# A change to a kernel

A Trainium2 kernel in raw Bass. Each change is traced through the code before it is run; then its result is given, and at the end why.

## The inputs

From the reference program:

~~~python
kernel_name = 'mk_hybrid_d1_jaxref_r8_847b2b'
~~~

The reference program's inputs, by name, type and shape:

~~~text
L0_attn_a_x: float32 [1, 1024, 256]
L0_attn_a_qkv_w: float32 [768, 256]
L0_attn_a_qkv_norm_w: float32 [256]
L0_attn_a_proj_w: float32 [256, 256]
L0_attn_a_proj_norm_w: float32 [256]
L0_attn_a_norm_w: float32 [256]
L0_attn_a_s: float32 [16]
L0_attn_b_wq: float32 [256, 256]
L0_attn_b_wk: float32 [256, 256]
L0_attn_b_wv: float32 [256, 256]
L0_attn_b_wo: float32 [256, 256]
L0_attn_b_fq1_w: float32 [16, 16]
L0_attn_b_fq1_b: float32 [16]
L0_attn_b_fq2_w: float32 [16, 16]
L0_attn_b_fq2_b: float32 [16]
L0_attn_b_fk1_w: float32 [16, 16]
L0_attn_b_fk1_b: float32 [16]
L0_attn_b_fk2_w: float32 [16, 16]
L0_attn_b_fk2_b: float32 [16]
L0_attn_b_norm_w: float32 [16]
L0_ffn_router_w: float32 [256, 8]
L0_ffn_router_b: float32 [8]
L0_ffn_expert_w: float32 [8, 256, 256]
L0_ffn_expert_b: float32 [8, 256]
L0_ffn_out_w: float32 [256, 256]
L0_ffn_out_b: float32 [256]
~~~

## The kernel

This version passes the check below. Parts that the changes do not touch are left out, as marked.

~~~python
from contextlib import ExitStack
import numpy as np
import concourse.bass as bass
from concourse import mybir
F32 = mybir.dt.float32
F32R = mybir.dt.float32r
U32 = mybir.dt.uint32
ALU = mybir.AluOpType
ACT = mybir.ActivationFunctionType
AX = mybir.AxisListType
P = 128
T = 1024
D = 256
KH = D // P
HEADS = 16
DH = D // HEADS
NT = T // P
E = 8
GROUPS = E * D // 512
SLOTS = HEADS
EPS32 = float(np.finfo(np.float32).eps)
LN_EPS = 1e-5
NORM_EPS = 1e-6
HEAD_EPS = 1e-5
QK_SCALE = DH ** -0.5
C_ID, C_ONE, C_CAUSAL, C_DIFF, C_BLOCK, C_TT, C_PAIR, C_IOTA, C_EVEN, C_ODD, C_SECOND, C_REV, C_END = (
    0, 128, 256, 384, 512, 640, 768, 896, 904, 905, 906, 907, 908)
S_DECAY, S_HNORM, S_ROUTER, S_S, S_END = 0, 2, 3, 19, 35
R_QKVN, R_NORM, R_PROJN, R_B1, R_B2, R_OUTB, R_RB, R_END = (
    0, 256, 512, 768, 1280, 1792, 2048, 2056)
def head_of(j, i):
    return 8 * (i // 2) + 2 * j + i % 2
def build(nc, x, cst, small, rows, wqkv, wproj, bdiag, wq, wk, wv, wo, wexp, bexp, wout, out):
    with ExitStack() as ctx:
        def sb(name, shape, dt=F32):
            return ctx.enter_context(nc.sbuf_tensor(name, shape, dt))
        def sem(name):
            return ctx.enter_context(nc.semaphore(name))
        def psum(name, shape):
            return ctx.enter_context(nc.psum_tensor(name, shape, F32))
        S = psum("S", [P, 4 * 512])
        TA = psum("TA", [P, 512])
        TF = psum("TF", [P, 512])
        EX = psum("EX", [P, 2, 512])
# ... lines 45 to 107 left out
        z2 = sb("z2", [P, D])
        sq = sb("sq", [P, D])
        sq2 = sb("sq2", [P, D])
        sums = sb("sums", [P, 2])
        u1 = sb("u1", [P, 1])
        u2 = sb("u2", [P, HEADS])
        r2 = sb("r2", [P, HEADS])
        r2m = sb("r2m", [P, 1])
# ... lines 116 to 151 left out
        at_st, at_mv, at_u, at_rs, at_h, at_hT, at_hi, at_lo = (
            sem("at_st"), sem("at_mv"), sem("at_u"), sem("at_rs"), sem("at_h"), sem("at_hT"), sem("at_hi"), sem("at_lo"))
        at_proj, at_projv, at_f, at_qk, at_v, at_turned, at_qT, at_kT, at_ql, at_kl = (
            sem("at_proj"), sem("at_projv"), sem("at_f"), sem("at_qk"), sem("at_v"), sem("at_turned"), sem("at_qT"), sem("at_kT"),
            sem("at_ql"), sem("at_kl"))
        at_sc, at_p, at_kv, at_ocopy, at_o, at_state, at_sbd = sem("at_sc"), sem("at_p"), sem("at_kv"), sem("at_ocopy"), sem("at_o"), sem("at_state"), sem("at_sbd")
        at_sq, at_z1, at_u1, at_u2, at_r2, at_z2, at_zT, at_zhi, at_zlo, at_y, at_x = (
            sem("at_sq"), sem("at_z1"), sem("at_u1"), sem("at_u2"), sem("at_r2"), sem("at_z2"), sem("at_zT"),
            sem("at_zhi"), sem("at_zlo"), sem("at_y"), sem("at_x"))
        f_st, f_mv, f_u, f_rs, f_xn, f_xr, f_T, f_hi, f_lo, f_lg = (
# ... lines 162 to 172 left out
        G_STEPS = 8
        def since(eng, s, n):
            if not isinstance(n, int) or n > 0:
                eng.wait_ge(s, n)
        def steps(eng, step, between):
            step(0, "a", None, "a", False, False)
            between()
            step(1, "a", "a", "a", True, False)
            with eng.Fori(2, NT - 1) as n:
                step(n, "a", "a", "a", True, True)
            step(NT - 1, "a", "a", "b", True, True)
            step(NT, "b", "a", "b", True, True)
            with eng.Fori(NT + 1, 2 * NT - 1) as n:
                step(n, "b", "b", "b", True, True)
            step(2 * NT - 1, "b", "b", None, True, True)
            step(2 * NT, None, "b", None, True, True)
            step(2 * NT + 1, None, None, None, False, True)
        block = ctx.enter_context(nc.Block())
        @block.sync
# ... lines 192 to 212 left out
        def _(pool):
# ... lines 214 to 220 left out
            def start(kind, n):
                since(pool, at_v, n)
                since(pool, at_u, n + 1)
                if kind == "a":
                    pool.tensor_tensor(rs_a[:], var_a[:], mhalf[:, 0:1], ALU.pow).then_inc(s_pow, 1)
                    pool.wait_ge(s_pow, n + 1)
                    pool.tensor_tensor(rs_a[:], rs_a[:], wmean[:, 0:1], ALU.mult).then_inc(at_rs, 1)
                else:
                    pool.tensor_tensor(rs_a[:], var_a[:], mhalf[:, 0:1], ALU.pow).then_inc(at_rs, 1)
            def decayed_k(n):
                since(pool, at_qk, 2 * n + 2)
                pool.tensor_tensor(kl[:].rearrange("p (h d) -> p h d", d=DH),
                                   qk[:, D:2 * D].rearrange("p (h d) -> p h d", d=DH),
                                   lam_k[:].unsqueeze(2).to_broadcast([P, HEADS, DH]), ALU.mult).then_inc(at_kl, 1)
            def decayed_q(n):
                since(pool, at_qT, n + 1)
                pool.tensor_tensor(qTl[:], qT[:], lam_q[:], ALU.mult).then_inc(at_ql, 1)
            def products(n):
                since(pool, at_f, n - NT + 1)
                pool.tensor_tensor(qk[:, 0:D], f1[:, 0:D], f2[:, 0:D], ALU.mult).then_inc(at_qk, 1)
            def norms(kind, n):
                if kind == "a":
                    since(pool, at_u2, n + 1)
                    pool.tensor_tensor(r2[:, 0:1], u2[:, 0:1], mhalf[:, 0:1], ALU.pow).then_inc(s_pow2, 1)
                    pool.wait_ge(s_pow2, n + 1)
                    pool.tensor_tensor(r2m[:], r2[:, 0:1], wmean[:, 1:2], ALU.mult).then_inc(at_r2, 1)
                else:
                    since(pool, at_u2, n + 1)
                    pool.tensor_tensor(r2[:], u2[:], mhalf[:], ALU.pow).then_inc(at_r2, 1)
            def own_heads(kind, n):
                since(pool, at_state, n + 1)
                state, sbd = (state_a, sbd_a) if kind == "a" else (state_b, sbd_b)
                pool.tensor_tensor(sbd[:], state[:], c[:, C_BLOCK:C_BLOCK + P].unsqueeze(1).to_broadcast([P, KH, P]),
                                   ALU.mult).then_inc(at_sbd, 1)
            def root_x(n):
                since(pool, f_u, n + 1)
                pool.tensor_tensor(rs_f[:], var_f[:], mhalf[:, 0:1], ALU.pow).then_inc(f_rs, 1)
            def biased_x(u):
                since(pool, f_x, u)
                pool.tensor_tensor(xr[:], xc[:], rw[:, R_OUTB:R_OUTB + D], ALU.add).then_inc(f_xr, 1)
            def step(n, kind, last, front, mix, tail):
                if front:
                    start(front, n + 1)
                if last:
                    root_x(n - 1)
                if kind:
                    own_heads(kind, n)
                if front == "a":
                    decayed_k(n + 1)
                if front == "b":
                    products(n + 1)
                if kind:
                    norms(kind, n)
                if front == "a":
                    decayed_q(n + 1)
                if mix:
                    biased_x(n - 1)
            def between():
                pool.wait_ge(ld_rows, 16)
                pool.wait_ge(s_ehi, 1)
                pool.tensor_tensor(we_lo[:, 1, :], we_f[:, 1, :], we_hi[:, 1, :].bitcast(F32),
                                   ALU.subtract).then_inc(s_elo, 1)
# ... lines 283 to 294 left out
        def _(act):
# ... lines 296 to 310 left out
            def second_ternary():
                act.wait_ge(s_mean, 2)
                act.activation(tern2, wproj_f[:].rearrange("p k n -> p (k n)"), ACT.Copy,
                               scale=wscale[:, 1:2]).then_inc(s_scaled, 1)
            def hi_h(n):
                since(act, at_hT, n + 1)
                act.activation(h_hi[:], S[:, 0:D], ACT.Copy).then_inc(at_hi, 1)
            def hi_x(u):
                since(act, f_T, u + 1)
                act.activation(x_hi[:], TF[:, D:2 * D], ACT.Copy).then_inc(f_hi, 1)
            def evac_qk(kind, n):
                since(act, at_rs, n + 1)
                if kind == "a":
                    since(act, at_proj, n + 1)
                    act.activation(qk[:, 0:D], S[:, 0:D], ACT.Copy, scale=rs_a[:, 0:1]).then_inc(at_qk, 1)
                    act.activation(qk[:, D:2 * D], S[:, D:2 * D], ACT.Copy, scale=rs_a[:, 0:1]).then_inc(at_qk, 1)
            def evac_v(kind, n):
                v0 = 2 * D if kind == "a" else 4 * D
                since(act, at_projv, n + 1)
                act.activation(v[:], S[:, v0:v0 + D], ACT.Copy, scale=rs_a[:, 0:1]).then_inc(at_v, 1)
            def evac_qT(n):
                since(act, at_turned, 2 * n + 1)
                act.activation(qT[:], S[:, 1536:1536 + D].rearrange("p (k t) -> p k t", k=KH), ACT.Copy).then_inc(at_qT, 1)
            def squares(kind, n):
                since(act, at_o, n + 1)
                if kind == "a":
                    act.activation(o_sb[:], TA[:, 0:D], ACT.Copy).then_inc(at_ocopy, 1)
                    since(act, at_ocopy, n + 1)
                    act.activation(sq[:], o_sb[:], ACT.Square, accum_out=sums[:, 0:1]).then_inc(at_sq, 1)
                    since(act, at_z1, n + 1)
                    act.activation(sq2[:], z1[:], ACT.Square, accum_out=sums[:, 1:2]).then_inc(s_sq2, 1)
                else:
                    act.activation(sq[:], TA[:, 0:D], ACT.Square).then_inc(at_sq, 1)
            def hi_z(n):
                since(act, at_zT, n + 1)
                act.activation(z_hi[:], TA[:, 0:D], ACT.Copy).then_inc(at_zhi, 1)
            def tanh(u):
                since(act, f_d, u + 1)
                act.activation(th[:], dl[:], ACT.Tanh, scale=0.5).then_inc(f_th, 1)
            def gelu(u, g):
                since(act, f_ex, GROUPS * u + g + 1)
                act.activation(hb[:, g, :], EX[:, g % 2, :], ACT.Gelu_apprx_tanh).then_inc(f_gelu, 1)
            def hi_a(u):
                since(act, f_aT, u + 1)
                act.activation(a_hi[:], TF[:, 0:D], ACT.Copy).then_inc(f_ahi, 1)
            def step(n, kind, last, front, mix, tail):
                if tail:
                    gelu(n - 2, 2)
                if mix:
                    hi_x(n - 1)
                if front:
                    hi_h(n + 1)
                if tail:
                    gelu(n - 2, 3)
                if front:
                    evac_qk(front, n + 1)
                if mix:
                    tanh(n - 1)
                    gelu(n - 1, 0)
                if tail:
                    hi_a(n - 2)
                if kind:
                    squares(kind, n)
                if front:
                    evac_v(front, n + 1)
                if mix:
                    gelu(n - 1, 1)
                if front:
                    evac_qT(n + 1)
                if kind:
                    hi_z(n)
            def between():
                act.activation(wr_hi[:], sm[:, S_ROUTER:S_ROUTER + KH * E].rearrange("p (k e) -> p k e", k=KH), ACT.Copy)
                act.activation(pair[:], c[:, C_PAIR:C_PAIR + P], ACT.Copy)
                act.wait_ge(ld_be, 16)
                act.wait_ge(s_fill, 1)
                act.activation(be[0:2, :], be_f[:], ACT.Copy).then_inc(s_be, 1)
                act.wait_ge(ld_wout, 16)
                act.activation(wout_hi[:], wout_f[:], ACT.Copy)
                act.wait_ge(ld_b, 16 * 5)
                act.activation(wb_hi[:, :, 4 * D:5 * D], wv_f[:], ACT.Copy)
                act.wait_ge(s_fold, 1)
                act.activation(wb_hi[:, :, 0:4 * D], S[:].rearrange("p (k n) -> p k n", k=KH), ACT.Copy)
                act.wait_ge(s_wos, 1)
                act.activation(wo_hi[:], wo_s[:], ACT.Copy).then_inc(s_bhi, 1)
            act.wait_ge(ld_wproj, 16)
            second_ternary()
            hi_h(0)
            evac_qk("a", 0)
            evac_v("a", 0)
            evac_qT(0)
            act.wait_ge(ld_e, 16)
            act.activation(we_hi[:], we_f[:], ACT.Copy).then_inc(s_ehi, 1)
            steps(act, step, between)
        @block.tensor
        def _(pe):
            pe.wait_ge(ld_c, 16)
            for m in range(2):
                pe.wait_ge(s_abs, m + 1)
                pe.matmul((TA, TF)[m][:, 0:1], c[:, C_ONE:C_ONE + P], absum[:, m:m + 1], start=True, stop=True).then_inc(s_sum, 1)
            def turn_h(n):
                since(pe, at_h, n + 1)
                since(pe, at_p, 2 * n - 1)
                for k in range(KH):
                    last = pe.transpose(S[:, P * k:P * k + P], hn[:, P * k:P * k + P], ident)
                last.then_inc(at_hT, 1)
            def project(kind, n, part):
                if part == "qk":
                    since(pe, at_hi, n + 1)
                    since(pe, at_lo, n + 1)
                w_hi, w_lo, width = (wqkv_t, None, 3 * D) if kind == "a" else (wb_hi, wb_lo, 5 * D)
                passes = [(h_hi, w_hi), (h_lo, w_hi)] + ([(h_hi, w_lo)] if w_lo is not None else [])
                n0, n1, done = (0, width - D, at_proj) if part == "qk" else (width - D, width, at_projv)
                for k in range(KH):
                    for i, (h, w) in enumerate(passes):
                        for c0 in range(n0, n1, 512):
                            c1 = min(c0 + 512, n1)
                            last = pe.matmul(S[:, c0:c1], h[:, P * k:P * k + P], w[:, k, c0:c1],
                                             start=(k == 0 and i == 0), stop=(k == KH - 1 and i == len(passes) - 1))
                last.then_inc(done, 1)
            def turn_qk(n):
                since(pe, at_qk, 2 * n + 2)
                for base, m in ((1536, 0), (0, 1)):
                    for f in range(KH):
                        last = pe.transpose(S[:, base + P * f:base + P * f + P],
                                            qk[:, D * m + P * f:D * m + P * f + P], ident)
                    last.then_inc(at_turned, 1)
            def scores(n, half, u=None):
                if half == 0:
                    since(pe, at_qT, n + 1)
                    since(pe, at_kT, n + 1)
                    since(pe, at_v, n + 1)
                for m in range(8):
                    i, j = m // 2, 2 * half + m % 2
                    rows_j = slice(32 * j, 32 * j + 32)
                    last = pe.matmul(S[:, 512 * j + P * i:512 * j + P * i + P], kT[rows_j, i % 2, i // 2, :],
                                     qT[rows_j, i // 2, :], start=True, stop=True)
                    if m == 7:
                        last.then_inc(at_sc, 1)
                    elif u is not None:
                        expert(u, 2 + half, m)
            def state_products(kind, n):
                since(pe, at_x, n)
                since(pe, at_sbd, n + 1)
                q, sbd = (qT, sbd_b) if kind == "b" else (qTl, sbd_a)
                if kind == "a":
                    since(pe, at_ql, n + 1)
                    since(pe, at_kl, n + 1)
                for f in range(KH):
                    pe.matmul(TA[:, P * f:P * f + P], q[:, f, :], sbd[:, f, :], start=(f == 0), stop=False,
                              skip_group_check=True)
                for f in range(KH):
                    lhs = qk[:, D + P * f:D + P * f + P] if kind == "b" else kl[:, P * f:P * f + P]
                    last = pe.matmul(TA[:, D + P * f:D + P * f + P], lhs, v[:, P * f:P * f + P], start=False, stop=True,
                                     skip_group_check=True)
                last.then_inc(at_kv, 1)
            def heads(n, half, u=None):
                if half == 0:
                    since(pe, at_state, n + 1)
                since(pe, at_p, 2 * n + 1 + half)
                for m in range(8):
                    j, i = 2 * half + m // 4, m % 4
                    h = head_of(j, i)
                    last = pe.matmul(TA[:, DH * h:DH * h + DH], pr[:, 4 * j + i, :], v[:, DH * h:DH * h + DH],
                                     start=False, stop=True, skip_group_check=True)
                    if m < 7 and u is not None:
                        expert(u, half, m)
                if half == 1:
                    last.then_inc(at_o, 1)
            def turn_z(n):
                since(pe, at_z2, n + 1)
                for k in range(KH):
                    last = pe.transpose(TA[:, P * k:P * k + P], z2[:, P * k:P * k + P], ident)
                last.then_inc(at_zT, 1)
            def project_out(kind, n):
                since(pe, at_zhi, n + 1)
                since(pe, at_zlo, n + 1)
                w_hi, w_lo = (wproj_t, None) if kind == "a" else (wo_hi, wo_lo)
                passes = [(z_hi, w_hi), (z_lo, w_hi)] + ([(z_hi, w_lo)] if w_lo is not None else [])
                for k in range(KH):
                    for i, (z, w) in enumerate(passes):
                        last = pe.matmul(TA[:, D:2 * D], z[:, P * k:P * k + P], w[:, k, :],
                                         start=(k == 0 and i == 0), stop=(k == KH - 1 and i == len(passes) - 1))
                last.then_inc(at_y, 1)
            def turn_x(u):
                since(pe, f_xn, u + 1)
                for k in range(KH):
                    last = pe.transpose(TF[:, D + P * k:D + P * k + P], xn[:, P * k:P * k + P], ident)
                last.then_inc(f_T, 1)
            def router(u):
                since(pe, f_hi, u + 1)
                since(pe, f_lo, u + 1)
                for k in range(KH):
                    for i, (h, w) in enumerate(((x_hi, wr_hi), (x_hi, wr_lo), (x_lo, wr_hi))):
                        last = pe.matmul(TF[:, D:D + E], h[:, P * k:P * k + P], w[:, k, :],
                                         start=(k == 0 and i == 0), stop=(k == KH - 1 and i == 2))
                last.then_inc(f_lg, 1)
            def expert(u, g, m):
                cols = slice(512 * g, 512 * g + 512)
                if m == 0:
                    since(pe, f_gelu, GROUPS * u + g - 1)
                    pe.matmul(EX[:, g % 2, :], pair[:], be[:, cols], start=True, stop=False)
                else:
                    k, i = (m - 1) // 3, (m - 1) % 3
                    h, w = ((x_hi, we_hi), (x_hi, we_lo), (x_lo, we_hi))[i]
                    last = pe.matmul(EX[:, g % 2, :], h[:, P * k:P * k + P], w[:, k, cols],
                                     start=False, stop=(m == 6))
                    if m == 6:
                        last.then_inc(f_ex, 1)
            def experts(u, g):
                for m in range(7):
                    expert(u, g, m)
            def turn_a(u, last_tile):
                since(pe, f_acc, E * u + E)
                if not last_tile:
                    since(pe, f_g, G_STEPS * (u + 1) + 1)
                for k in range(KH):
                    last = pe.transpose(TF[:, P * k:P * k + P], acc[:, 1, P * k:P * k + P], ident)
                last.then_inc(f_aT, 1)
            def mix_out(u):
                since(pe, f_ahi, u + 1)
                since(pe, f_alo, u + 1)
                for k in range(KH):
                    for i, (h, w) in enumerate(((a_hi, wout_hi), (a_hi, wout_lo), (a_lo, wout_hi))):
                        last = pe.matmul(TF[:, 0:D], h[:, P * k:P * k + P], w[:, k, :],
                                         start=(k == 0 and i == 0), stop=(k == KH - 1 and i == 2))
                last.then_inc(f_y, 1)
            def step(n, kind, last, front, mix, tail):
                if kind:
                    scores(n, 0, n - 2 if tail else None)
                elif tail:
                    experts(n - 2, 2)
                if last:
                    project_out(last, n - 1)
                if kind:
                    scores(n, 1, n - 2 if tail else None)
                elif tail:
                    experts(n - 2, 3)
                if mix:
                    turn_x(n - 1)
                if front:
                    turn_h(n + 1)
                if kind:
                    state_products(kind, n)
                if front:
                    project(front, n + 1, "qk")
                if mix:
                    router(n - 1)
                if kind:
                    heads(n, 0, n - 1 if mix else None)
                elif mix:
                    experts(n - 1, 0)
                if tail:
                    turn_a(n - 2, not mix)
                if kind:
                    heads(n, 1, n - 1 if mix else None)
                elif mix:
                    experts(n - 1, 1)
                if front:
                    project(front, n + 1, "v")
                if tail:
                    mix_out(n - 2)
                if front:
                    turn_qk(n + 1)
                if kind:
                    turn_z(n)
            def between():
                pe.wait_ge(ld_b, 16 * 5)
                since(pe, at_qT, 2)
                since(pe, at_kT, 2)
                for k in range(KH):
                    for m, w in enumerate((wq_n, wk_n, wq_n, wk_n)):
                        for f in range(KH):
                            last = pe.matmul(S[:, 1024 * k + D * m + P * f:1024 * k + D * m + P * f + P],
                                             w[:, f, P * k:P * k + P], bd[:, m, :], start=True, stop=True)
                last.then_inc(s_fold, 1)
                pe.wait_ge(s_blo, 1)
                pe.wait_ge(s_bhi, 1)
                pe.wait_ge(s_elo, 2)
                pe.wait_ge(s_be, 2)
            pe.wait_ge(s_tern, 1)
            turn_h(0)
            project("a", 0, "qk")
            project("a", 0, "v")
            turn_qk(0)
            pe.wait_ge(s_tern, 2)
            steps(pe, step, between)
        @block.vector
        def _(dve):
            dve.wait_ge(ld_sm, 16)
            dve.tensor_scalar(neg_s[:], sm[:, S_S:S_S + HEADS], -1.0, None, ALU.mult).then_inc(s_neg, 1)
            dve.tensor_scalar(neg_sf[:], sm[:, S_DECAY:S_DECAY + KH], -1.0, None, ALU.mult).then_inc(s_neg, 1)
            def mean_magnitude(m, loaded, w, count):
                dve.wait_ge(loaded, 16)
                dve.tensor_reduce(absum[:, m:m + 1], w[:].rearrange("p k n -> p (k n)"), AX.X, ALU.add,
                                  apply_absolute_value=True).then_inc(s_abs, 1)
                dve.wait_ge(s_sum, m + 1)
                dve.tensor_scalar(wmean[:, m:m + 1], (TA, TF)[m][:, 0:1], 1.0 / count, 1e-5, ALU.mult,
                                  ALU.max).then_inc(s_lt, 1)
                dve.wait_ge(s_lt, 2 * m + 1)
                dve.reciprocal(wscale[:, m:m + 1], wmean[:, m:m + 1]).then_inc(s_mean, 1)
            def ternary(m, src, width, dst):
                dve.wait_ge(s_scaled, m + 1)
                dve.tensor_scalar(tern_lt[:, 0:width], src, -0.5, None, ALU.is_lt).then_inc(s_lt, 1)
                dve.wait_ge(s_lt, 2 * m + 2)
                dve.scalar_tensor_tensor(out=dst, in0=src, scalar=0.5, in1=tern_lt[:, 0:width], op0=ALU.is_gt,
                                         op1=ALU.subtract).then_inc(s_tern, 1)
            def tile_of(kind, n):
                src, slot = (xs, n) if kind == "a" else (xf, n - NT)
                return src[:, slot, :] if isinstance(slot, int) else src[:, bass.ds(slot, 1), :]
            def prep(kind, n):
                xt = tile_of(kind, n)
                dve.bn_stats(st_a[:], xt).then_inc(at_st, 1)
                since(dve, at_st, n + 1)
                dve.sem_inc(passed, 1)
                dve.bn_aggr(mv_a[:], st_a[:]).then_inc(at_mv, 1)
                since(dve, at_mv, n + 1)
                if kind == "a":
                    dve.tensor_scalar(var_a[:], mv_a[:, 1:2], 1.0 + EPS32, LN_EPS * EPS32, ALU.mult,
                                      ALU.add).then_inc(at_u, 1)
                    since(dve, at_hT, n)
                    dve.scalar_tensor_tensor(out=hn[:], in0=xt, scalar=mv_a[:, 0:1], in1=rw[:, R_QKVN:R_QKVN + D],
                                             op0=ALU.subtract, op1=ALU.mult).then_inc(at_h, 1)
                else:
                    dve.tensor_scalar(var_a[:], mv_a[:, 1:2], LN_EPS, None, ALU.add).then_inc(at_u, 1)
                    since(dve, at_hT, n)
                    dve.tensor_scalar(hn[:], xt, mv_a[:, 0:1], None, ALU.subtract).then_inc(at_h, 1)
            def lo_h(n):
                since(dve, at_hi, n + 1)
                dve.tensor_tensor(h_lo[:], S[:, 0:D], h_hi[:].bitcast(F32), ALU.subtract).then_inc(at_lo, 1)
            def features(n):
                since(dve, at_rs, n + 1)
                since(dve, at_proj, n + 1)
                dve.scalar_tensor_tensor(out=f1[:], in0=S[:, 0:512], scalar=rs_a[:, 0:1], in1=rw[:, R_B1:R_B1 + 512],
                                         op0=ALU.mult, op1=ALU.add)
                dve.scalar_tensor_tensor(out=f2[:], in0=S[:, 512:1024], scalar=rs_a[:, 0:1],
                                         in1=rw[:, R_B2:R_B2 + 512], op0=ALU.mult, op1=ALU.add).then_inc(at_f, 1)
                since(dve, at_f, n - NT + 1)
                dve.tensor_tensor(qk[:, D:2 * D], f1[:, D:2 * D], f2[:, D:2 * D], ALU.mult).then_inc(at_qk, 1)
            def even_odd_k(n):
                since(dve, at_turned, 2 * n + 2)
                dve.tensor_tensor(kT[:].rearrange("p e k t -> p e (k t)"),
                                  S[:, 0:D].unsqueeze(1).to_broadcast([P, 2, D]),
                                  c[:, C_EVEN:C_EVEN + 2].unsqueeze(2).to_broadcast([P, 2, D]),
                                  ALU.mult).then_inc(at_kT, 1)
            def mask(kind, n, half):
                if True:
                    since(dve, at_sc, 2 * n + 1 + half)
                    m = (decay[:, 8 * half:8 * half + 8, :] if kind == "a" else
                         causal.unsqueeze(1).to_broadcast([P, 8, P]))
                    dve.tensor_tensor(pr[:, 8 * half:8 * half + 8, :],
                                      S[:, 1024 * half:1024 * half + 1024].rearrange("p (s t) -> p s t", t=P), m,
                                      ALU.mult).then_inc(at_p, 1)
            def outputs(kind, n):
                if kind == "a":
                    since(dve, at_ocopy, n + 1)
                    dve.tensor_tensor(z2[:], o_sb[:], norm2[:], ALU.mult).then_inc(at_z2, 1)
                    dve.tensor_tensor(z1[:], o_sb[:], rw[:, R_NORM:R_NORM + D], ALU.mult).then_inc(at_z1, 1)
                    since(dve, at_sq, n + 1)
                    dve.tensor_scalar(u1[:], sums[:, 0:1], EPS32 / D, EPS32 * NORM_EPS / QK_SCALE ** 2, ALU.mult,
                                      ALU.add).then_inc(at_u1, 1)
                    since(dve, s_sq2, n + 1)
                    since(dve, at_u1, n + 1)
                    dve.scalar_tensor_tensor(out=u2[:, 0:1], in0=sums[:, 1:2], scalar=1.0 / D, in1=u1[:],
                                             op0=ALU.mult, op1=ALU.add).then_inc(at_u2, 1)
                else:
                    since(dve, at_sq, n + 1)
                    dve.tensor_reduce(u2[:], sq[:].rearrange("p (h d) -> p h d", d=DH), AX.X, ALU.add).then_inc(at_u1, 1)
                    since(dve, at_u1, n + 1)
                    dve.tensor_scalar(u2[:], u2[:], 1.0 / DH, HEAD_EPS / QK_SCALE ** 2, ALU.mult,
                                      ALU.add).then_inc(at_u2, 1)
                    since(dve, at_r2, n + 1)
                    dve.tensor_tensor(z2[:].rearrange("p (h d) -> p h d", d=DH),
                                      TA[:, 0:D].rearrange("p (h d) -> p h d", d=DH),
                                      r2[:].unsqueeze(2).to_broadcast([P, HEADS, DH]), ALU.mult).then_inc(at_z2, 1)
            def add_state(kind, n):
                since(dve, at_sbd, n + 1)
                since(dve, at_kv, n + 1)
                if kind == "a":
                    for f in range(KH):
                        last = dve.scalar_tensor_tensor(
                            out=state_a[:, f, :], in0=state_a[:, f, :], scalar=lam_p[:, f:f + 1],
                            in1=TA[:, D + P * f:D + P * f + P], op0=ALU.mult, op1=ALU.add)
                    last.then_inc(at_state, 1)
                else:
                    dve.tensor_tensor(state_b[:], state_b[:], TA[:, D:2 * D].rearrange("p (f t) -> p f t", f=KH),
                                      ALU.add).then_inc(at_state, 1)
            def lo_z(n):
                since(dve, at_zhi, n + 1)
                dve.tensor_tensor(z_lo[:], TA[:, 0:D], z_hi[:].bitcast(F32), ALU.subtract).then_inc(at_zlo, 1)
            def residual_a(kind, n):
                xt = tile_of(kind, n)
                since(dve, f_xr, n)
                since(dve, at_y, n + 1)
                if kind == "a":
                    since(dve, at_r2, n + 1)
                    dve.scalar_tensor_tensor(out=xc[:], in0=TA[:, D:2 * D], scalar=r2m[:, 0:1], in1=xt,
                                             op0=ALU.mult, op1=ALU.add).then_inc(at_x, 1)
                else:
                    dve.tensor_tensor(xc[:], TA[:, D:2 * D], xt, ALU.add).then_inc(at_x, 1)
            def stats_x(u):
                since(dve, at_x, u + 1)
                dve.bn_stats(st_f[:], xc[:]).then_inc(f_st, 1)
                since(dve, f_st, u + 1)
                dve.sem_inc(passed, 1)
                dve.bn_aggr(mv_f[:], st_f[:]).then_inc(f_mv, 1)
                since(dve, f_mv, u + 1)
                dve.tensor_scalar(var_f[:], mv_f[:, 1:2], LN_EPS, None, ALU.add).then_inc(f_u, 1)
            def norm_x(u):
                since(dve, f_T, u)
                since(dve, f_rs, u + 1)
                dve.tensor_scalar(xn[:], xc[:], mv_f[:, 0:1], rs_f[:, 0:1], ALU.subtract, ALU.mult).then_inc(f_xn, 1)
            def lo_x(u):
                since(dve, f_hi, u + 1)
                dve.tensor_tensor(x_lo[:], TF[:, D:2 * D], x_hi[:].bitcast(F32), ALU.subtract).then_inc(f_lo, 1)
            def choose(u):
                since(dve, f_lg, u + 1)
                dve.tensor_tensor(lg[:], TF[:, D:D + E], rw[:, R_RB:R_RB + E], ALU.add).then_inc(f_g, 1)
                since(dve, f_g, G_STEPS * u + 1)
                dve.sem_inc(passed, 1)
# ... lines 731 to 736 left out
                since(dve, f_th, u + 1)
                dve.tensor_scalar(g12[:, 0:1], th[:], 0.5, 0.5, ALU.mult, ALU.add)
                dve.tensor_scalar(g12[:, 1:2], th[:], -0.5, 0.5, ALU.mult, ALU.add).then_inc(f_g, 1)
                since(dve, f_g, G_STEPS * u + 5)
                for i in range(2):
                    dve.tensor_scalar(oh[:, i, :], c[:, C_IOTA:C_IOTA + E], ixf[:, i:i + 1], g12[:, i:i + 1],
                                      ALU.is_equal, ALU.mult).then_inc(f_g, 1)
                since(dve, f_g, G_STEPS * u + 7)
                dve.tensor_tensor(gates[:], oh[:, 0, :], oh[:, 1, :], ALU.add).then_inc(f_g, 1)
                since(dve, f_g, G_STEPS * u + 8)
            def combine(u, g):
                since(dve, f_gelu, GROUPS * u + g + 1)
                for e in (2 * g, 2 * g + 1):
                    h = hb[:, g, D * (e % 2):D * (e % 2) + D]
                    if e == 0:
                        since(dve, f_aT, u)
                        dve.tensor_scalar(acc[:, 0, :], h, gates[:, 0:1], None, ALU.mult).then_inc(f_acc, 1)
                    else:
                        since(dve, f_acc, E * u + e)
                        dve.scalar_tensor_tensor(out=acc[:, e % 2, :], in0=h, scalar=gates[:, e:e + 1],
                                                 in1=acc[:, (e + 1) % 2, :], op0=ALU.mult, op1=ALU.add).then_inc(f_acc, 1)
            def lo_a(u):
                since(dve, f_ahi, u + 1)
                dve.tensor_tensor(a_lo[:], TF[:, 0:D], a_hi[:].bitcast(F32), ALU.subtract).then_inc(f_alo, 1)
            def residual_f(u):
                xt = xf[:, u, :] if isinstance(u, int) else xf[:, bass.ds(u, 1), :]
                since(dve, f_xr, u + 1)
                since(dve, f_y, u + 1)
                dve.tensor_tensor(xt, TF[:, 0:D], xr[:], ALU.add).then_inc(f_x, 1)
            def step(n, kind, last, front, mix, tail):
                if front:
                    prep(front, n + 1)
                if last:
                    residual_a(last, n - 1)
                    stats_x(n - 1)
                if kind:
                    mask(kind, n, 0)
                if last:
                    norm_x(n - 1)
                if tail:
                    combine(n - 2, 2)
                if mix:
                    lo_x(n - 1)
                if front:
                    lo_h(n + 1)
                if kind:
                    add_state(kind, n)
                    mask(kind, n, 1)
                if tail:
                    combine(n - 2, 3)
                if front == "b":
                    features(n + 1)
                if mix:
                    choose(n - 1)
                    combine(n - 1, 0)
                if tail:
                    lo_a(n - 2)
                if kind:
                    outputs(kind, n)
                if mix:
                    combine(n - 1, 1)
                if tail:
                    residual_f(n - 2)
                if front:
                    even_odd_k(n + 1)
                if kind:
                    lo_z(n)
            def between():
                dve.wait_ge(s_ehi, 1)
                dve.tensor_tensor(we_lo[:, 0, :], we_f[:, 0, :], we_hi[:, 0, :].bitcast(F32),
                                  ALU.subtract).then_inc(s_elo, 1)
                dve.wait_ge(ld_b, 16 * 5)
                dve.tensor_scalar(wo_s[:], wo_f[:], sm[:, S_HNORM:S_HNORM + 1], None, ALU.mult).then_inc(s_wos, 1)
                dve.wait_ge(s_be, 1)
                dve.scalar_tensor_tensor(out=be[0:2, :], in0=be[0:2, :].bitcast(F32),
                                         scalar=c[0:2, C_SECOND:C_SECOND + 1], in1=be_f[:], op0=ALU.mult,
                                         op1=ALU.add).then_inc(s_be, 1)
                dve.wait_ge(s_bhi, 1)
                dve.tensor_tensor(wr_lo[:], sm[:, S_ROUTER:S_ROUTER + KH * E].rearrange("p (k e) -> p k e", k=KH),
                                  wr_hi[:].bitcast(F32), ALU.subtract)
                dve.tensor_tensor(wout_lo[:], wout_f[:], wout_hi[:].bitcast(F32), ALU.subtract)
                dve.tensor_tensor(wb_lo[:, :, 4 * D:5 * D], wv_f[:], wb_hi[:, :, 4 * D:5 * D].bitcast(F32),
                                  ALU.subtract)
                dve.tensor_tensor(wb_lo[:, :, 0:4 * D], S[:].rearrange("p (k n) -> p k n", k=KH),
                                  wb_hi[:, :, 0:4 * D].bitcast(F32), ALU.subtract)
                dve.wait_ge(s_wos, 1)
                dve.tensor_tensor(wo_lo[:], wo_s[:], wo_hi[:].bitcast(F32), ALU.subtract).then_inc(s_blo, 1)
                dve.wait_ge(ld_rows, 16)
            mean_magnitude(0, ld_wqkv, wqkv_f, 3 * D * D)
            dve.wait_ge(ld_x0, 16)
# ... lines 827 to 831 left out
            ternary(1, tern2, KH * D, wproj_t[:].rearrange("p k n -> p (k n)"))
            even_odd_k(0)
            dve.wait_ge(s_exp, 1)
            dve.tensor_tensor(decay[:], decay[:], causal.unsqueeze(1).to_broadcast([P, SLOTS, P]),
# ... lines 836 to 840 left out
def halves(a):
    return np.ascontiguousarray(a.reshape(KH, P, -1).transpose(1, 0, 2))
def constants():
    p, t = np.arange(P)[:, None], np.arange(P)[None, :]
    a = np.zeros((P, C_END), np.float32)
    a[:, C_ID:C_ID + P] = p == t
    a[:, C_ONE:C_ONE + P] = 1
    a[:, C_CAUSAL:C_CAUSAL + P] = p <= t
    a[:, C_DIFF:C_DIFF + P] = np.maximum(t - p, 0)
    a[:, C_BLOCK:C_BLOCK + P] = p // DH == t // DH
    a[:, C_TT:C_TT + P] = t
    a[0:2, C_PAIR:C_PAIR + P] = 1
    a[:, C_IOTA:C_IOTA + E] = np.arange(E)
    a[:, C_EVEN:C_EVEN + 1] = p // DH % 2 == 0
    a[:, C_ODD:C_ODD + 1] = p // DH % 2 == 1
    a[1, C_SECOND] = -1
    a[:, C_REV:C_REV + 1] = P - p
    return a
def kernel(**inputs):
# ... lines 860 to 862 left out
    A, B, F = "L0_attn_a_", "L0_attn_b_", "L0_ffn_"
    small = np.zeros((P, S_END), np.float32)
    small[:, S_DECAY:S_DECAY + KH] = np.repeat(a[A + "s"], DH).reshape(KH, P).T
    small[:, S_HNORM] = np.tile(a[B + "norm_w"], P // DH)
    small[:, S_ROUTER:S_S] = halves(a[F + "router_w"]).reshape(P, KH * E)
    small[:, S_S:S_END] = a[A + "s"]
    rows = np.concatenate([
        a[A + "qkv_norm_w"], a[A + "norm_w"], a[A + "proj_norm_w"],
        np.tile(a[B + "fq1_b"], HEADS), np.tile(a[B + "fk1_b"], HEADS),
        np.tile(a[B + "fq2_b"], HEADS), np.tile(a[B + "fk2_b"], HEADS),
        a[F + "out_b"], a[F + "router_b"]])[None, :]
    bdiag = np.zeros((P, 4, P), np.float32)
    for m, name in enumerate(("fq1_w", "fk1_w", "fq2_w", "fk2_w")):
        for h in range(P // DH):
            bdiag[DH * h:DH * h + DH, m, DH * h:DH * h + DH] = a[B + name].T
    experts = a[F + "expert_w"].transpose(1, 0, 2).reshape(D, E * D)
    arrays = {
# ... lines 880 to 885 left out
    arrays = {f"in_{k}": np.ascontiguousarray(w) for k, w in arrays.items()}
    nc = bacc.Bacc("TRN2", target_bir_lowering=False, num_devices=1)
    args = [nc.dram_tensor(k, w.shape, mybir.dt.from_np(w.dtype), kind="ExternalInput").ap() for k, w in arrays.items()]
    args.append(nc.dram_tensor("out_0", (1, T, D), F32, kind="ExternalOutput").ap())
# ... lines 890 to 893 left out
~~~

## The check

Each version is built for the chip and then run in the instruction-level simulator with its race detector on. The run must end, and the outputs must be finite and agree with the reference within bounds. A version can fail by a data race, a semaphore race, a deadlock, NaN or inf, wrong values, a read of memory that it has not written, or a refusal by the build. The simulator fills memory that was never written with NaN and refuses most reads of bytes that still belong to an earlier tile. The race detector takes semaphore waits and drains, with what follows from them, as order. Queue order serves between TensorE's matmuls and transposes, except in the row-tile case below; on another engine it does not order a compute instruction's write after an earlier compute instruction's read, whatever the distance. It also counts as data races, when nothing orders them, two engines on one PSUM bank and 32-partition quadrant, reads included; two matmuls from different row tiles of one tiling mode into one bank and quadrant; and two Pool instructions in which different Q7 cores both read or both write the same 16 partitions, the cores being counted from each operand's start partition. A wait on an engine's compute instruction covers its earlier compute instructions. Most reads of SBUF or PSUM bytes last written under another tensor's name are refused, padding included.

## Change 1, to the kernel above

~~~diff
--- before.py
+++ after.py
@@ -337,10 +337,11 @@
                     act.activation(o_sb[:], TA[:, 0:D], ACT.Copy).then_inc(at_ocopy, 1)
                     since(act, at_ocopy, n + 1)
                     act.activation(sq[:], o_sb[:], ACT.Square, accum_out=sums[:, 0:1]).then_inc(at_sq, 1)
+                else:
+                    act.activation(sq[:], TA[:, 0:D], ACT.Square).then_inc(at_sq, 1)
+            def squares_z(n):
                     since(act, at_z1, n + 1)
                     act.activation(sq2[:], z1[:], ACT.Square, accum_out=sums[:, 1:2]).then_inc(s_sq2, 1)
-                else:
-                    act.activation(sq[:], TA[:, 0:D], ACT.Square).then_inc(at_sq, 1)
             def hi_z(n):
                 since(act, at_zT, n + 1)
                 act.activation(z_hi[:], TA[:, 0:D], ACT.Copy).then_inc(at_zhi, 1)
@@ -354,6 +355,8 @@
                 since(act, f_aT, u + 1)
                 act.activation(a_hi[:], TF[:, 0:D], ACT.Copy).then_inc(f_ahi, 1)
             def step(n, kind, last, front, mix, tail):
+                if last:
+                    hi_z(n - 1)
                 if tail:
                     gelu(n - 2, 2)
                 if mix:
@@ -372,13 +375,12 @@
                 if kind:
                     squares(kind, n)
                 if front:
+                    evac_qT(n + 1)
                     evac_v(front, n + 1)
+                if kind == "a":
+                    squares_z(n)
                 if mix:
                     gelu(n - 1, 1)
-                if front:
-                    evac_qT(n + 1)
-                if kind:
-                    hi_z(n)
             def between():
                 act.activation(wr_hi[:], sm[:, S_ROUTER:S_ROUTER + KH * E].rearrange("p (k e) -> p k e", k=KH), ACT.Copy)
                 act.activation(pair[:], c[:, C_PAIR:C_PAIR + P], ACT.Copy)
@@ -435,7 +437,7 @@
                         last = pe.transpose(S[:, base + P * f:base + P * f + P],
                                             qk[:, D * m + P * f:D * m + P * f + P], ident)
                     last.then_inc(at_turned, 1)
-            def scores(n, half, u=None):
+            def scores(n, half, u=None, last_z=False):
                 if half == 0:
                     since(pe, at_qT, n + 1)
                     since(pe, at_kT, n + 1)
@@ -449,6 +451,8 @@
                         last.then_inc(at_sc, 1)
                     elif u is not None:
                         expert(u, 2 + half, m)
+                    if m == 3 and last_z:
+                        turn_z(n - 1)
             def state_products(kind, n):
                 since(pe, at_x, n)
                 since(pe, at_sbd, n + 1)
@@ -537,8 +541,10 @@
                 last.then_inc(f_y, 1)
             def step(n, kind, last, front, mix, tail):
                 if kind:
-                    scores(n, 0, n - 2 if tail else None)
+                    scores(n, 0, n - 2 if tail else None, last is not None)
                 elif tail:
+                    if last:
+                        turn_z(n - 1)
                     experts(n - 2, 2)
                 if last:
                     project_out(last, n - 1)
@@ -567,16 +573,14 @@
                 elif mix:
                     experts(n - 1, 1)
                 if front:
+                    turn_qk(n + 1)
                     project(front, n + 1, "v")
                 if tail:
                     mix_out(n - 2)
-                if front:
-                    turn_qk(n + 1)
-                if kind:
-                    turn_z(n)
             def between():
                 pe.wait_ge(ld_b, 16 * 5)
                 since(pe, at_qT, 2)
+                since(pe, at_v, 2)
                 since(pe, at_kT, 2)
                 for k in range(KH):
                     for m, w in enumerate((wq_n, wk_n, wq_n, wk_n)):
@@ -666,6 +670,14 @@
                     since(dve, at_ocopy, n + 1)
                     dve.tensor_tensor(z2[:], o_sb[:], norm2[:], ALU.mult).then_inc(at_z2, 1)
                     dve.tensor_tensor(z1[:], o_sb[:], rw[:, R_NORM:R_NORM + D], ALU.mult).then_inc(at_z1, 1)
+                else:
+                    since(dve, at_sq, n + 1)
+                    dve.tensor_reduce(u2[:], sq[:].rearrange("p (h d) -> p h d", d=DH), AX.X, ALU.add).then_inc(at_u1, 1)
+                    since(dve, at_u1, n + 1)
+                    dve.tensor_scalar(u2[:], u2[:], 1.0 / DH, HEAD_EPS / QK_SCALE ** 2, ALU.mult,
+                                      ALU.add).then_inc(at_u2, 1)
+            def output_scales(kind, n):
+                if kind == "a":
                     since(dve, at_sq, n + 1)
                     dve.tensor_scalar(u1[:], sums[:, 0:1], EPS32 / D, EPS32 * NORM_EPS / QK_SCALE ** 2, ALU.mult,
                                       ALU.add).then_inc(at_u1, 1)
@@ -674,11 +686,6 @@
                     dve.scalar_tensor_tensor(out=u2[:, 0:1], in0=sums[:, 1:2], scalar=1.0 / D, in1=u1[:],
                                              op0=ALU.mult, op1=ALU.add).then_inc(at_u2, 1)
                 else:
-                    since(dve, at_sq, n + 1)
-                    dve.tensor_reduce(u2[:], sq[:].rearrange("p (h d) -> p h d", d=DH), AX.X, ALU.add).then_inc(at_u1, 1)
-                    since(dve, at_u1, n + 1)
-                    dve.tensor_scalar(u2[:], u2[:], 1.0 / DH, HEAD_EPS / QK_SCALE ** 2, ALU.mult,
-                                      ALU.add).then_inc(at_u2, 1)
                     since(dve, at_r2, n + 1)
                     dve.tensor_tensor(z2[:].rearrange("p (h d) -> p h d", d=DH),
                                       TA[:, 0:D].rearrange("p (h d) -> p h d", d=DH),
@@ -767,6 +774,7 @@
                 if front:
                     prep(front, n + 1)
                 if last:
+                    lo_z(n - 1)
                     residual_a(last, n - 1)
                     stats_x(n - 1)
                 if kind:
@@ -793,14 +801,14 @@
                     lo_a(n - 2)
                 if kind:
                     outputs(kind, n)
+                if front:
+                    even_odd_k(n + 1)
+                if kind:
+                    output_scales(kind, n)
                 if mix:
                     combine(n - 1, 1)
                 if tail:
                     residual_f(n - 2)
-                if front:
-                    even_odd_k(n + 1)
-                if kind:
-                    lo_z(n)
             def between():
                 dve.wait_ge(s_ehi, 1)
                 dve.tensor_tensor(we_lo[:, 0, :], we_f[:, 0, :], we_hi[:, 0, :].bitcast(F32),
~~~

### Trace

1. The hunks in order.
- ACT `squares`: the z1 square (writes `sq2`, `sums[:,1:2]`, increments `s_sq2`) becomes `squares_z`.
- ACT `step`: `hi_z(n - 1)` moves to the top under `last`. `evac_qT` goes before `evac_v`, and `squares_z` follows under kind "a".
- PE `scores`: `turn_z(n - 1)` after m == 3 (bank TA). With no kind it precedes `experts(n - 2, 2)`.
- PE `step`: `turn_qk` (S banks 3 and 0) precedes project "v" (bank 1 for a, bank 2 for b). The tail `turn_z` goes.
- PE `between`: adds `since(pe, at_v, 2)`.
- DVE: `outputs` is split, with `output_scales` after `even_odd_k`. `lo_z(n - 1)` sits before `residual_a`.

2. Does every tile still get each moved call once? Step 0 has last None, so no `turn_z`. Step 1 has `scores(1, 0, None, True)`, giving `turn_z(0)`. In a middle trip n = 4, `turn_z(3)` waits at_z2 >= 4. Step 8 has last "a" and gives `turn_z(7)`. Step 16 has kind None, last "b" and tail, so it takes the `elif` and gives `turn_z(15)`. `hi_z` and `lo_z` follow the same `last`, covering 0 to 15. `squares_z` runs for 0 to 7, so s_sq2 reaches n+1 as waited. All counts agree.

3. Can PE hang in the middle of scores? `turn_z(n-1)` needs at_z2 >= n from DVE step n-1. For kind a it comes from `outputs`, after at_ocopy. For kind b `output_scales` waits at_r2 from Pool `norms(n-1)`, which waits at_u2 from `outputs`. In step n-1 DVE meets `even_odd_k(n)` first, whose at_turned needs `turn_qk(n)`. That needs at_qk >= 2n+2: for a from `evac_qk`, ahead of `squares` on ACT; for b from `features` and Pool `products`, both ahead of the blocked points. Nothing here waits on step n of PE.

4. Kind a, second link: `output_scales(n)` waits s_sq2 from ACT `squares_z(n)`, which follows `evac_qT(n+1)` and `evac_v(n+1)`. Those need at_turned and at_projv from PE, after `heads(n,1)`. PE before them needs at_p, and `turn_a` needs f_acc from `combine(n-2,3)`, all earlier on DVE than `outputs`. `squares_z` needs at_z1, set before `even_odd_k`. No cycle.

5. Top of step n: ACT blocks in `hi_z(n-1)` on at_zT >= n. Could PE first need a later gelu? The interleaved `expert(n-2, 2, 0)` waits f_gelu >= 4(n-2)+1, which is `gelu(n-2, 0)` from step n-1. Group 3, in half 1, waits for `gelu(n-2, 1)`, also step n-1. DVE does `prep(n+1)` (at_hT >= n+1, from `turn_h(n)` in step n-1), then `lo_z(n-1)` on at_zhi. `project_out(n-1)` then has at_zhi and at_zlo, and `residual_a` gets at_y. Its f_xr >= n-1 is `biased_x(n-2)` from Pool step n-1. This closes.

6. own_heads waits at_state n+1 while add_state waits at_sbd n+1. That would be circular unless at_sbd starts with one increment in the left-out Pool lines. The unchanged code runs, so the count is offset by an initial zeroed sbd; own_heads(n) then prepares n+1. The change leaves both counts alone.

7. Bank TA. Before `turn_z(n-1)` the readers are `add_state(n-1)` (DVE, earlier than z2), the o_sb copy (z2 waits at_ocopy) and, for b, the ACT Square (at_sq, then at_u1, at_u2, at_r2) and the z2 multiply itself. Each is behind at_z2. After it, `hi_z` waits at_zT, `lo_z` waits at_zhi, `project_out` waits both, `residual_a` waits at_y, and `state_products(n)` waits `since(pe, at_x, n)`. ACT and DVE never read TA together. The transpose's effect on the bits, which the Trainium skill's PSUM page places over the bank and its quadrants, falls when the heads(n-1) group is finished, and `start=(f == 0)` opens the next one afterwards.

8. Scores use 32-row tiles; do the transposes meet them? Tile j writes S bank j, `turn_z` writes TA, and the experts write EX. No bank is shared.

9. S banks after the swap. `turn_qk(n+1)` writes banks 3 and 0. Mask(n,1), reading banks 2 and 3, is behind at_p >= 2n+2 in `heads(n,1)`, still ahead on PE. Mask(n,0) is behind `turn_h`'s at_p >= 2n+1. Bank 0's qk values are read before at_qk; for b, both features reads precede at_f and hence at_qk. Project "v" then writes bank 1 or 2 while ACT reads bank 3 and DVE bank 0: separate banks. Is bank 1 free for a? Its last reader was mask(n,0). `evac_v` reads it after at_projv. Next `scores(n+1,0)` waits at_qT, at_kT and at_v, so all three readers are done.

10. Who relied on at_qT covering `evac_v`? The fold in `between` overwrites all S banks, and evac_v(1) now comes after evac_qT(1). The added `since(pe, at_v, 2)` closes it. Pool `decayed_q` uses at_qT only for qT. Pool `start` uses at_v directly, so rs_a is free: evac_qk precedes evac_v on ACT, and DVE features reads precede at_qk, hence `turn_qk`, hence at_projv.

11. Buffers whose cover may have gone with the old end-of-step waits:
- `sums` and `sq`: squares(n) waits at_o, from heads behind at_p of mask(n,1), a later DVE instruction than output_scales(n-1). The read is covered although at_z2 for a no longer implies it.
- `o_sb`: same chain. `z1`: DVE rewrites it after at_ocopy(n), later on ACT than squares_z(n-1).
- `z2`: outputs(n) follows at_ocopy or at_r2 of tile n, behind heads(n), which PE issues after turn_z(n-1).
- `u1`, `u2`, `r2m`: residual_a(n) waits at_r2 >= n+1 before the next output_scales. In step 8, outputs("b") writes u2 after residual_a("a", 7) has waited at_r2 >= 8. Between b tiles output_scales waits at_r2.
- `z_hi`, `z_lo`: project_out(n-2) precedes turn_z(n-1) on PE, and had waited at_zlo; residual_a(n-2) waited at_y. Closed.
- `hb` slot 3: gelu(n-2,3) against combine(n-3,3) in step n-1. hi_z(n-1) waits at_zT, from at_z2, from DVE work after that combine. In steps with a kind, slot 1 is covered by at_o.
- `var_a`, `hn`: even_odd_k(n) on DVE implies at_qk, hence at_rs; hn has its own at_hT wait.
- `v`, `qT`, `kT`: at_projv and at_turned still come after PE's heads(n,1).

12. Does `turn_qk` wait longer before project "v" so that something starves? It needs only qk evacuations, which never wait for at_projv of the same tile. Pool's `start(n+1)` waits at_v >= n+1, which is evac_v(n) from step n-1. Closed.

13. Operands are unchanged kinds on the same engines, and every since in the moved calls takes n or a loop expression as before. Parts of choose and the preambles are left out, but no moved line depends on new content there.

14. Weighing: no fault was met. The riskiest new access is the fold's write to S against evac_v(1), closed by `since(pe, at_v, 2)`; next is sums' reuse, closed through at_p and at_o. The forecast is a pass, with some doubt for the unseen lines.

Verdict before the run: it passes the check (chance of passing: 90 in 100).

### Result

The version passed the check.

## Why change 1 passed

A near version failed with a data race:

~~~text
PsumBankConflict: PSUM bank conflict (core 0): PE WRITE(S) and the earlier Activation READ(S) both use PSUM bank 1, partitions 0-31, and nothing orders them: the earlier instruction is Activation instruction #35 and engine PE is only synchronized with Activation instructions through #34.
Prior Instruction I-310 : ACT Activation wait:S[at_projv]>=2 out=[dt.float32@v_set:[[256, 128], [1, 256]]] in=[dt.float32@S_set+512:[[2048, 128], [1, 256]], 0, dt.float32@rs_a_set:[[1, 128], [1, 1]], 0] func=ActivationFunctionType.Copy  update:S[at_v]++1
[cut]
~~~

From that version to this one:

~~~diff
--- before.py
+++ after.py
@@ -581,4 +581,5 @@
                 pe.wait_ge(ld_b, 16 * 5)
                 since(pe, at_qT, 2)
+                since(pe, at_v, 2)
                 since(pe, at_kT, 2)
                 for k in range(KH):
~~~

The change moves `evac_qT(n + 1)` ahead of `evac_v(front, n + 1)` on ACT. In the kernel before it, `evac_v` stood first, so the fold's `since(pe, at_qT, 2)` in `between` also covered the read of v: the check states that "A wait on an engine's compute instruction covers its earlier compute instructions." After the swap that wait no longer reaches `evac_v("a", 1)`.

The fold writes all four S banks. Its k = 0, m = 2 and 3 outputs fill columns 512 to 1023, which is bank 1, and `evac_v("a", 1)` reads `S[:, 512:768]` there. The added `since(pe, at_v, 2)` waits for that read itself. The at_v wait in `scores` would come only after the fold.

The near version lacks only that line. Its message prints the ACT reader with `S[at_projv]>=2`, input `S_set+512` and update `S[at_v]++1`: `evac_v("a", 1)`. PE is ordered with Activation only "through #34", likely `evac_qT(1)`; the read is #35. The PE instruction is cut from the message, but in the code only the fold fits: it is PE's first write to S after `project("a", 1, "v")`, and the next ones, in `scores(1, 0)`, wait `since(pe, at_v, n + 1)`.

The bank rule comes from the check and the message. The Trainium skill's PSUM page likewise says that two engines on one bank and quadrant at once collide. No chip run is given (not run).

The trace in hindsight. Step 10 decided it: it asks "Who relied on at_qT covering `evac_v`?" and closes it with the added wait.

Step 11 has two false remarks. It says of `sums` that "at_z2 for a no longer implies it"; at_z2 for kind a never did, since the old `outputs` also issued the z2 multiply before the reads of `sums`. The cover through at_p and at_o holds. It also says "outputs(n) follows at_ocopy or at_r2"; for kind b the at_r2 wait and the z2 write are now in `output_scales`.

Its `hb` slot 3 cover by `hi_z(n-1)` is missing in step 17, where last is None; there `hi_a(14)` of step 16 gives it, through f_aT and f_acc. Step 3 says that DVE "meets `even_odd_k(n)` first"; that holds for kind b only, since for kind a `outputs` sets at_z2 before it.

Step 6 guessed a left-out initial at_sbd increment. The pass settles that the unseen lines raise no fault in the check.

To carry over. When two evacuations on one engine swap order, look for waits on the formerly later one that silently covered the other, including one-time blocks such as `between`, and wait on the moved read's own semaphore before its bank is overwritten.
